# A change to a kernel

A Trainium2 kernel in raw Bass. Each change is traced through the code before it is run; then its result is given, and at the end why.

## The inputs

From the reference program:

~~~python
kernel_name = 'mk_gnn_resnorm_d1_gnn_r8_4e3f2a'
~~~

The reference program's inputs, by name, type and shape:

~~~text
x: float32 [1250, 768]
src: int32 [20000]
dst: int32 [20000]
L0_gnn_W1: float32 [768, 2048]
L0_gnn_att_src1: float32 [4, 512]
L0_gnn_att_dst1: float32 [4, 512]
L0_gnn_b1: float32 [2048]
L0_gnn_W2: float32 [2048, 768]
L0_gnn_att_src2: float32 [1, 768]
L0_gnn_att_dst2: float32 [1, 768]
L0_gnn_b2: float32 [768]
~~~

## The kernel

This version passes the check below. Parts that the changes do not touch are left out, as marked.

~~~python
from contextlib import ExitStack
import concourse.bass as bass
from concourse import mybir
F32 = mybir.dt.float32
F32R = mybir.dt.float32r
BF16 = mybir.dt.bfloat16
U16 = mybir.dt.uint16
I32 = mybir.dt.int32
ALU = mybir.AluOpType
ACT = mybir.ActivationFunctionType
AX = mybir.AxisListType
RMAX = bass.bass_isa.ReduceOp.max
N = 1250
E = 20000
B = 125
NB = N // B
PAIRS = E // (2 * B)
D = 768
H = 4
HC = 512
KD = D // 128
# ... lines 22 to 24 left out
DH = D // 2
SLOPE = 0.2
UP = 1 / SLOPE - 1
EPS = 1e-5
MASKED = -1.0e30
BANK = 512
BB = 4
CW = BB * B
TCH = [(0, BB), (BB, 2 * BB), (2 * BB, NB)]
SLOTS = 4
# ... lines 35 to 56 stand in the diff
            return ctx.enter_context(nc.semaphore(name))
        cursor = [((nc.sbuf_base + 31) // 32) * 32]
        top = [cursor[0]]
        def sb(name, shape, dt):
            size = 1
            for s in shape[1:]:
                size *= s
            size *= {F32: 4, F32R: 4, I32: 4, BF16: 2, U16: 2}[dt]
            t = nc.alloc_sbuf_tensor_at(name, shape, dt, offset=cursor[0])
            cursor[0] += ((size + 31) // 32) * 32
            top[0] = max(top[0], cursor[0])
            return t
        C = sb("counts", [B, NB, N], U16)
# ... lines 70 to 90 left out
        mhalf = sb("mhalf", [B, 1], F32)
        base0 = cursor[0]
        W1hi = sb("W1hi", [128, KD, HC], F32R)
        W1lo = sb("W1lo", [128, KD, HC], F32R)
        w1raw = sb("w1raw", [128, KD, HC], F32)
        hhi = sb("hhi", [B, NB, HC], F32R)
        hlo = sb("hlo", [B, NB, HC], F32R)
        base1 = cursor[0]
        cursor[0] = base1 - 2 * NB * HC * 4
        xall = sb("xall", [B, NB, D], F32)
# ... lines 101 to 106 stand in the diff
        walo = sb("walo", [128, KD, 2 * H], F32R)
        junk_w = sb("junk_w", [128, 2, HC], BF16)
        dst_i = sb("dst_i", [PAIRS, 2, B], I32)
        src_i = sb("src_i", [PAIRS, 2, B], I32)
        dst_f = sb("dst_f", [PAIRS, 2, B], F32)
        src_f = sb("src_f", [PAIRS, 2, B], F32)
        blk_lo = sb("blk_lo", [PAIRS, NB], F32)
        blk_hi = sb("blk_hi", [PAIRS, NB], F32)
        pairid = sb("pairid", [PAIRS, 1], F32)
        pairrv = sb("pairrv", [PAIRS, 1], F32)
# ... lines 117 to 123 left out
        live_late = cursor[0]
# ... lines 125 to 129 left out
        rng_i = sb("rng_i", [1, 5, NB], I32)
        cursor[0] = base1
        PThi = sb("PThi", [B, 2, NB, B], F32R)
        PTlo = sb("PTlo", [B, 2, NB, B], F32R)
        xr = sb("xr", [128, 2, 2, KD * B], F32R)
        b1row = sb("b1row", [B, HID], F32)
        vbuf = sb("vbuf", [B, 2, HC], F32)
        ebuf = sb("ebuf", [B, 2, HC], F32)
        arow = sb("arow", [B, H, N], F32)
        assert cursor[0] - N * 4 >= base1 + 2 * NB * KD * B * 4
# ... lines 140 to 145 stand in the diff
        h2f = sb("h2f", [B, NB, D], F32)
        hThi = sb("hThi", [128, 2, KH, B], F32R)
        hTlo = sb("hTlo", [128, 2, KH, B], F32R)
        hblk = sb("hblk", [B, 2, HID], F32)
        a2row = sb("a2row", [B, 2, D], F32)
        w2raw = sb("w2raw", [128, 3, D], F32)
        a2junk = sb("a2junk", [B, 2, D], BF16)
        cursor[0] = base0
        h2hi = sb("h2hi", [B, NB, D], F32R)
        h2lo = sb("h2lo", [B, NB, D], F32R)
# ... lines 156 to 159 left out
        assert cursor[0] <= base0 + 2 * KC * D * 4
        cursor[0] = base0 + 2 * KC * D * 4 + NB * D * 4
        y = sb("y", [B, NB, D], F32)
        b2row = sb("b2row", [B, D], F32)
        xres = sb("xres", [B, 2, D], F32)
        nbr2 = sb("nbr2", [B, N], BF16)
        assert top[0] <= nc.sbuf_usable_end, (top[0], nc.sbuf_usable_end)
        PS = ctx.enter_context(nc.psum_tensor("ps", [128, 8, BANK], F32))
        ld_edges = sem("ld_edges")
        ld_x = [sem(f"ld_x{i}") for i in range(NB // XL)]
# ... lines 170 to 178 stand in the diff
        ld_w2 = [sem(f"ld_w2{i}") for i in range(3)]
        ld_b2 = sem("ld_b2")
        ld_xres = [sem(f"ld_xres{i}") for i in range(2)]
        out_stored = sem("out_stored")
        consts = sem("consts")
        consts_v = sem("consts_v")
        edges_f = sem("edges_f")
        ecol_ps = sem("ecol_ps")
        ecol_sb = sem("ecol_sb")
        plan = sem("plan")
        keys_red = sem("keys_red")
        ranges = sem("ranges")
# ... lines 191 to 196 stand in the diff
        h_lo = sem("h_lo")
        mm_done = sem("mm_done")
        wa_done = sem("wa_done")
        wa_hi = sem("wa_hi")
        wa_lo = sem("wa_lo")
        zeroed = sem("zeroed")
        oh_done = sem("oh_done")
        sq_done = sem("sq_done")
        ohd_done = sem("ohd_done")
        oh_free = sem("oh_free")
        c_done = sem("c_done")
# ... lines 208 to 252 left out
        def count_bank(s, c):
            return PS[0:B, 2 + 3 * s + c, 0:(TCH[c][1] - TCH[c][0]) * B]
        def x_banks(s):
            return (0, 5, 2)[s]
        block = ctx.enter_context(nc.Block())
        def edge_steps(eng, b):
            return (eng.value_load(rng_i[0:1, 0, b:b + 1], min_val=0, max_val=PAIRS - 2),
                    eng.value_load(rng_i[0:1, 1, b:b + 1], min_val=1, max_val=QUADS),
                    eng.value_load(rng_i[0:1, 2, b:b + 1], min_val=0, max_val=NB * QUADS))
        def at_pair(first, i, v):
            return nc.s_assert_within(first + 2 * i + v, 0, PAIRS - 1,
                                      skip_runtime_bounds_check_because="a block's steps end at the last pair")
        def act_relu(act, s, buf, row, up_dst):
            act.activation(buf[:, s, :], row, ACT.Relu, scale=UP, bias=up_dst).then_inc(z_done, 1)
        def pool_add(pool, g, s, buf, row):
            pool.wait_ge(z_done, g + 1)
            pool.tensor_tensor(buf[:, s, :], buf[:, s, :], row, ALU.add).then_inc(e_done, 1)
# ... lines 270 to 274 left out
        def act_split(act, g, s, hi):
            act.wait_ge(t_done, g + 1)
            act.activation(hi[:, s, 0:8, :].rearrange("p (a b) n -> p a (b n)", a=2),
                           PS[0:B, 2:4, 0:4 * B], ACT.Copy)
            act.activation(hi[:, s, 8:10, :].rearrange("p b n -> p (b n)"),
                           PS[0:B, 4, 0:2 * B], ACT.Copy).then_inc(pt_hi, 1)
        def dve_max(dve, g, b, row, scr, dcol):
# ... lines 282 to 288 left out
            dve.scalar_tensor_tensor(mneg[:], mx[:], -1.0, dcol, ALU.mult, ALU.subtract).then_inc(m_neg, 1)
# ... lines 290 to 304 left out
        def dve_split(dve, g, s, hi, lo):
            dve.wait_ge(pt_hi, g + 1)
            dve.tensor_tensor(lo[:, s, 0:8, :].rearrange("p (a b) n -> p a (b n)", a=2), PS[0:B, 2:4, 0:4 * B],
                              hi[:, s, 0:8, :].bitcast(F32).rearrange("p (a b) n -> p a (b n)", a=2), ALU.subtract)
            dve.tensor_tensor(lo[:, s, 8:10, :].rearrange("p b n -> p (b n)"), PS[0:B, 4, 0:2 * B],
                              hi[:, s, 8:10, :].bitcast(F32).rearrange("p b n -> p (b n)"), ALU.subtract
                              ).then_inc(pt_lo, 1)
        def pe_transpose(pe, g, s, buf):
            for bank, (lo, hi) in enumerate(TCH):
                for b in range(lo, hi):
                    t = pe.transpose(PS[0:B, 2 + bank, (b - lo) * B:(b - lo + 1) * B],
                                     buf[:, s, b * B:(b + 1) * B], ident[0:B, 0:B])
            t.then_inc(t_done, 1)
        @block.sync
        def _(sp):
            sp.dma_start(dst_i[:], dst.rearrange("(p u e) -> p u e", u=2, e=B)).then_inc(ld_edges, 16)
            sp.dma_start(src_i[:], src.rearrange("(p u e) -> p u e", u=2, e=B)).then_inc(ld_edges, 16)
            for i in range(NB // XL):
                sp.dma_start(xall[:, XL * i:XL * (i + 1), :], x[XL * i * B:XL * (i + 1) * B, :]
                             .rearrange("(b p) d -> p b d", p=B)).then_inc(ld_x[i], 16)
            def load_w1(h):
# ... lines 326 to 343 stand in the diff
                if n >= 3:
                    sp.wait_ge(wa_done, H * (n - 2))
                sp.dma_start(w1raw[:, 2 * (n % 3):2 * (n % 3) + 2, :],
                             W1[128 * (n // 2):128 * (n // 2) + 128, bass.ts(n % 2, 2 * HC)]
                             .rearrange("p (a c) -> p a c", a=2)).then_inc(ld_wk[n % 3], 16)
            sp.wait_ge(wa_done, 2 * H * KD)
# ... lines 350 to 382 stand in the diff
                sp.wait_ge(hid_stored[i], 16 * H * NB // 2)
            def load_w2(c):
                if c >= 3:
                    sp.wait_ge(w2_hi, c - 2)
                    sp.wait_ge(w2_lo, c - 2)
                sp.dma_start(w2raw[:, c % 3, :], W2[128 * c:128 * c + 128, :]).then_inc(ld_w2[c % 3], 16)
            def load_hb(b, s):
                if not (isinstance(b, int) and b < 2):
                    sp.wait_ge(ht_ps, 2 * b - 2)
# ... lines 392 to 400 left out
            with sp.Fori(1, NB // 2) as k:
# ... lines 402 to 405 left out
            def load_xres(b, s):
                if not (isinstance(b, int) and b < 2):
# ... lines 408 to 415 left out
            with sp.Fori(1, NB // 2) as k:
# ... lines 417 to 423 left out
        def _(pool):
# ... lines 425 to 433 left out
                      allow_small_or_imprecise_dtypes=True).then_inc(consts, 1)
            pool.iota(pairrv[:], [[1, 1]], base=PAIRS, channel_multiplier=-1,
                      allow_small_or_imprecise_dtypes=True).then_inc(consts, 1)
            pool.wait_ge(consts, 7)
            pool.affine_select(out=ident[:], in_=ident[:], compare_op=ALU.not_equal, fill=1.0, base=0,
                               pattern=[[-1, 128]], channel_multiplier=1).then_inc(consts, 1)
            pool.wait_ge(plan, 6)
            pool.partition_all_reduce(keyr[:], key[:], PAIRS, RMAX).then_inc(keys_red, 1)
            def split_w1(h, k):
# ... lines 443 to 460 stand in the diff
            for j in range(4):
                pool_add(pool, H * NB + j, j % 2, prow2, arow2[:])
            def step2(j, s):
                pow_var(j, s)
                if not isinstance(j, int):
                    pool_add(pool, H * NB + j + 4, s, prow2, arow2[:])
# ... lines 467 to 479 stand in the diff
                act.wait_ge(mm_done, 2 * NB * h + j + 1)
                act.activation(hhi[:, bass.ds(j, 1), :].rearrange("p o c -> p (o c)"), PS[0:B, s, :], ACT.Copy
                               ).then_inc(h_hi, 1)
            def clear(b):
                if b >= 2:
                    act.wait_ge(c_done, b - 1)
                act.activation(PS[0:B, 2 + 3 * (b % 2):5 + 3 * (b % 2), 0:CW],
                               zero[:].rearrange("p (o n) -> p o n", o=1).broadcast_to([B, 3, CW]), ACT.Copy
                               ).then_inc(zeroed, 1)
            def one_hots(b):
                first, count, before = edge_steps(act, b)
                with act.Fori(0, count) as i:
# ... lines 492 to 504 left out
            def counts_out(b):
                last = act.value_load(rng_i[0:1, 4, b:b + 1], min_val=SLOTS + DSLOTS, max_val=SLOTS * NB * QUADS + DSLOTS)
                act.wait_ge(oh_free, last)
                s = b % 2
                act.activation(C[:, b, 0:2 * CW].rearrange("p (a n) -> p a n", a=2),
                               PS[0:B, 2 + 3 * s:4 + 3 * s, 0:CW], ACT.Copy)
                act.activation(C[:, b, 2 * CW:N], count_bank(s, 2), ACT.Copy).then_inc(c_done, 1)
            def row_out(to, set_):
                p = 2 + 3 * set_
                act.activation(to[:, 0:2 * CW].rearrange("p (a n) -> p a n", a=2), PS[0:B, p:p + 2, 0:CW], ACT.Copy)
# ... lines 515 to 543 stand in the diff
                elif what == "scores":
                    if b == 0:
                        split_h(0, NB - 3, 1)
                    for c in (range(2) if b == 0 else (2,)):
                        act.wait_ge(rows_ps, c + 1)
                        act.activation(rows[:, TCH[c][0] * B:TCH[c][1] * B],
                                       PS[0:2 * H, c % 2, 0:(TCH[c][1] - TCH[c][0]) * B], ACT.Copy).then_inc(rows_sb, 1)
                    if b == 1:
                        act.wait_ge(al_ps, 1)
                        act.activation(al[:], PS[0:B, 1, 0:2 * H * NB].rearrange("p (b v) -> p v b", v=2 * H), ACT.Copy
                                       ).then_inc(al_sb, 1)
                        counts_out(NB - 2)
            def scores(h, b, s):
                act_relu(act, s, prow, arow[:, H - 1 - h, :], al_up[:, h, bass.ds(b, 1)])
# ... lines 558 to 564 stand in the diff
            scores(0, 0, 0)
            scores(0, 1, 1)
            counts_out(NB - 1)
            act_exp(act, 0, 0, prow)
            act_exp(act, 1, 1, prow)
            split_h(0, NB - 2, 0)
            split_h(0, NB - 1, 1)
            for h in range(1, H):
                act.wait_ge(bc_ps, h + 1)
                row_out(arow[:, H - 1 - h, :], h % 2).then_inc(bc_sb, 1)
# ... lines 575 to 578 left out
            act_exp(act, 2, 0, prow)
            for h in range(H):
                def step(j, s):
                    g = NB * h + j
                    more = lambda n: not (h == H - 1 and isinstance(j, int) and j + n >= NB)
                    nxt = lambda n: (h + 1, j + n - NB) if isinstance(j, int) and j + n >= NB else (h, j + n)
                    if more(3):
                        act_exp(act, g + 3, 1 - s, prow)
                    last = isinstance(j, int) and j == NB - 1
                    if more(2) and not last:
                        act.wait_ge(mm_done, 2 * NB * h + NB + j + 1)
                        act_split(act, g + 2, s, PThi)
                    act.wait_ge(v_done, g + 1)
                    if not (isinstance(j, int) and j < 2 and h == 0):
                        act.wait_ge(hid_stored[s], stored(h, j, s))
                    act.activation(ebuf[:, s, :], vbuf[:, s, :], ACT.Relu, scale=-1.0).then_inc(neg_done, 1)
                    act.wait_ge(neg_done, g + 1)
# ... lines 596 to 601 stand in the diff
                def stored(h, j, s):
                    return 16 * (NB // 2) * h + 8 * (j - s)
                def split_w1_of(h1, k):
                    if isinstance(k, int) and k == 0:
                        act.wait_ge(ld_w1, 16 * (h1 + 1))
                        act.wait_ge(mm_done, 2 * NB * (h1 - 1) + NB)
# ... lines 608 to 614 stand in the diff
                if not (isinstance(b, int) and b == 0):
                    act.wait_ge(h2_ps, n - 1)
                act.wait_ge(ht_ps, n + 1)
                act.activation(hThi[:, half, :, :].rearrange("p (a k) n -> p a (k n)", a=2),
                               PS[:, 4 + 2 * half:6 + 2 * half, 0:4 * B], ACT.Copy).then_inc(ht_hi, 1)
            def h2_out(b, s):
                act.wait_ge(h2_ps, 2 * b + 2)
                act.activation(h2f[:, bass.ds(b, 1), :].rearrange("p o (a n) -> p (o a) n", a=2),
                               PS[0:B, 2 * s:2 * s + 2, 0:DH], ACT.Copy).then_inc(h2_sb, 1)
            split_hT(0, 0, 0)
            for c in range(KC):
                act.wait_ge(ld_w2[c % 3], 16 * (c // 3 + 1))
                act.activation(W2hi[:, c, :], w2raw[:, c % 3, :], ACT.Copy).then_inc(w2_hi, 1)
# ... lines 628 to 633 left out
            steps(act, NB, 2, 2, lambda b, s: h2_step(b, s) if not (isinstance(b, int) and b == NB - 1) else h2_out(b, s))
            act.wait_ge(h2_ps, 2 * NB)
            act.wait_ge(h2_sb, NB)
            def split_h2(b, s):
                act.activation(h2hi[:, bass.ds(b, 1), :], h2f[:, bass.ds(b, 1), :], ACT.Copy).then_inc(h2_hi, 1)
# ... lines 639 to 646 left out
            act.activation(al2_up[:], al2[:, 1, :], ACT.Copy, scale=UP).then_inc(up_sb, 1)
# ... lines 648 to 653 left out
            with act.Fori(1, NB // 2) as k:
# ... lines 655 to 660 left out
            def step2(j, s):
                g = G2 + j
                more = lambda n: not (isinstance(j, int) and j + n >= NB)
# ... lines 664 to 671 left out
            steps(act, NB, 0, 4, step2)
        @block.vector
        def _(dve):
# ... lines 675 to 693 left out
            dve.tensor_copy(ecol[:].rearrange("p a n -> p (a n)"), PS[0:B, 7, 0:4 * PAIRS]).then_inc(ecol_sb, 1)
# ... lines 695 to 698 left out
            dve.tensor_tensor(rng_f[:, 1, :], keyr[0:1, 0:NB], rng_f[:, 3, :], ALU.subtract).then_inc(plan, 1)
# ... lines 700 to 709 left out
            dve.tensor_scalar(rng_f[:, 2, :], rng_f[:, 1, :], -2.0, float(PAIRS), ALU.mult, ALU.add
                              ).then_inc(plan, 1)
            dve.wait_ge(plan, 13)
            dve.tensor_tensor(rng_f[:, 0, :], rng_f[:, 2, :], rng_f[:, 3, :], ALU.min).then_inc(plan, 1)
            dve.wait_ge(plan, 14)
            dve.tensor_tensor_scan(rng_f[:, 3, :], ones1[:], rng_f[:, 1, :], 0.0, ALU.mult, ALU.add
                                   ).then_inc(plan, 1)
            dve.wait_ge(plan, 15)
            dve.tensor_tensor(rng_f[:, 2, :], rng_f[:, 3, :], rng_f[:, 1, :], ALU.subtract)
            dve.tensor_scalar(rng_f[:, 4, :], rng_f[:, 3, :], float(SLOTS), float(DSLOTS), ALU.mult, ALU.add
# ... lines 720 to 734 stand in the diff
                                  hhi[:, bass.ds(j, 1), :].bitcast(F32).rearrange("p o c -> p (o c)"),
                                  ALU.subtract).then_inc(h_lo, 1)
            def fold(n):
                k, half = n // 2, n % 2
                dve.wait_ge(ld_wk[n % 3], 16 * (n // 3 + 1))
                for i, v in enumerate((2 * half, H + 2 * half, 2 * half + 1, H + 2 * half + 1)):
                    if 4 * n + i >= 2:
                        dve.wait_ge(wa_done, 4 * n + i - 1)
                    dve.tensor_tensor_reduce(out=junk_w[:, i % 2, :], in0=w1raw[:, 2 * (n % 3) + i // 2, :],
                                             in1=attr[:, v, :], scale=1.0, scalar=0.0, op0=ALU.mult, op1=ALU.add,
                                             accum_out=wa_f[:, k, v:v + 1]).then_inc(wa_done, 1)
            def one_hots(b):
                first, count, before = edge_steps(dve, b)
                with dve.Fori(0, count) as i:
# ... lines 749 to 751 left out
                        for u in range(2):
                            oh = dve.tensor_scalar(oh_src[:, 2 * v + u, :], colid[:], ecol[:, 2 + u, bass.ds(pair, 1)], None,
                                                   ALU.is_equal)
                        oh.then_inc(oh_done, 1)
            dve.wait_ge(ranges, 1)
            dve.wait_ge(ecol_sb, 1)
            for what, b in PROLOGUE:
                if what == "counts":
                    one_hots(b)
# ... lines 761 to 767 stand in the diff
                elif what == "fold":
                    fold(b)
                    if b == 2 * KD - 1:
                        dve.wait_ge(wa_hi, 1)
# ... lines 772 to 778 stand in the diff
            maxima(0, 0)
            maxima(0, 1)
            split_h(0, NB - 2, 0)
            split_h(0, NB - 1, 1)
            dve_counts(dve, 0, 0, 0, prow)
            dve_counts(dve, 1, 1, 1, prow)
            maxima(0, 2)
            dve_split(dve, 0, 0, PThi, PTlo)
            maxima(0, 3)
            dve_counts(dve, 2, 2, 0, prow)
            dve_split(dve, 1, 1, PThi, PTlo)
            dve.wait_ge(c_done, NB)
            dve.wait_ge(bc_sb, H)
            dve.wait_ge(ld_b1, 16)
            for h in range(H):
                def step(j, s):
                    g = NB * h + j
                    more = lambda n: not (h == H - 1 and isinstance(j, int) and j + n >= NB)
                    at = lambda n: j + n - NB if isinstance(j, int) and j + n >= NB else j + n
                    dve.wait_ge(mm_done, 2 * NB * h + NB + j + 1)
                    dve.wait_ge(d_done, g + 1)
                    dve.scalar_tensor_tensor(vbuf[:, s, :], PS[0:B, s, :], rden[:, bass.ds(g, 1)],
                                             b1row[:, h * HC:(h + 1) * HC], ALU.mult, ALU.add).then_inc(v_done, 1)
                    if h == 0 and not isinstance(j, int):
                        maxima(0, j + 4)
                    if h + 1 < H and isinstance(j, int) and 6 <= j < 9:
                        maxima(h + 1, j - 6)
                    if more(3):
                        dve_counts(dve, g + 3, at(3), 1 - s, prow)
                    last = isinstance(j, int) and j == NB - 1
                    if more(2) and not last:
# ... lines 810 to 813 left out
                steps(dve, NB, 0, 4, step)
                if h + 1 < H:
                    def make(j, s):
                        split_h(h + 1, j, s)
                        if not (isinstance(j, int) and j >= NB - 3):
                            maxima(h + 1, j + 3)
                    steps(dve, NB, 0, 4, make)
                    dve_split(dve, NB * (h + 1) + 1, 1, PThi, PTlo)
            def split_hT(n, half):
                dve.wait_ge(ht_hi, n + 1)
                dve.tensor_tensor(hTlo[:, half, :, :].rearrange("p (a k) n -> p a (k n)", a=2),
                                  PS[:, 4 + 2 * half:6 + 2 * half, 0:4 * B],
                                  hThi[:, half, :, :].bitcast(F32).rearrange("p (a k) n -> p a (k n)", a=2),
                                  ALU.subtract).then_inc(ht_lo, 1)
            split_hT(0, 0)
            for c in range(KC):
                dve.wait_ge(w2_hi, c + 1)
                dve.tensor_tensor(W2lo[:, c, :], w2raw[:, c % 3, :], W2hi[:, c, :].bitcast(F32), ALU.subtract
# ... lines 832 to 835 left out
            def scores2(b, s):
                dve.wait_ge(h2_sb, b + 1)
                if not (isinstance(b, int) and b == 0):
# ... lines 839 to 847 left out
            steps(dve, NB, 2, 2, lambda b, s: h2_step(b, s) if not (isinstance(b, int) and b == NB - 1) else scores2(b, s))
# ... lines 849 to 851 left out
            def split_h2(b, s):
                dve.wait_ge(h2_hi, b + 1)
                dve.tensor_tensor(h2lo[:, bass.ds(b, 1), :], h2f[:, bass.ds(b, 1), :],
                                  h2hi[:, bass.ds(b, 1), :].bitcast(F32), ALU.subtract).then_inc(h2_lo, 1)
# ... lines 856 to 863 left out
            with dve.Fori(1, NB // 2) as k:
# ... lines 865 to 871 left out
            def step2(j, s):
                g = G2 + j
                more = lambda n: not (isinstance(j, int) and j + n >= NB)
# ... lines 875 to 877 left out
                banks = PS[0:B, 0:2, 0:DH] if s == 0 else PS[0:B, 5:7, 0:DH]
# ... lines 879 to 894 left out
                for a in range(2):
                    last = dve.bn_stats(bnst[:, a, :], y1[:, a * DH:(a + 1) * DH])
                last.then_inc(y_st, 1)
# ... lines 898 to 905 left out
                dve.tensor_scalar(y1, y1, mv[:, 0:1],
                                  rstd[:, bass.ds(j, 1)], ALU.subtract, ALU.mult).then_inc(y_done, 1)
            def xres_loaded(j, s):
                return 8 * (j - s) + 16
            steps(dve, NB, 0, 4, step2)
        @block.tensor
        def _(pe):
            pe.wait_ge(consts, 8)
            pe.wait_ge(edges_f, 2)
            for n in range(4):
                t = pe.transpose(PS[0:B, 7, n * PAIRS:(n + 1) * PAIRS], (dst_f, src_f)[n // 2][:, n % 2, :],
                                 ident[0:PAIRS, 0:PAIRS])
            t.then_inc(ecol_ps, 1)
# ... lines 919 to 928 stand in the diff
                                     xall[:, j, k * 128:(k + 1) * 128],
                                     ident[0:B, 0:B])
                t.then_inc(xt_ps, 1)
            def products(dst, parts, start, stop):
                (ahi, alo), (bhi, blo) = parts
                pe.matmul(dst, ahi, bhi, start=start, stop=False)
                pe.matmul(dst, ahi, blo, start=False, stop=False)
                return pe.matmul(dst, alo, bhi, start=False, stop=stop)
            def h_block(j):
                if j == 0:
                    pe.wait_ge(xt_lo, NB)
                    pe.wait_ge(w1_hi, KD)
                    pe.wait_ge(w1_lo, KD)
                if j >= 2:
                    pe.wait_ge(h_lo, j - 1)
                for k in range(KD):
                    t = products(PS[0:B, j % 2, :], ((xahi[:, k, j, :], xalo[:, k, j, :]), (W1hi[:, k, :], W1lo[:, k, :])),
                                 k == 0, k == KD - 1)
                t.then_inc(mm_done, 1)
            def counts(b):
                s = b % 2
                pe.wait_ge(zeroed, b + 1)
                t = pe.matmul(PS[0:B, 2 + 3 * s + b // BB, (b % BB) * B:(b % BB + 1) * B], ident_b[0:B, 0:B],
# ... lines 952 to 955 left out
                with pe.Fori(0, count) as i:
# ... lines 957 to 966 left out
            def score_rows(c):
                lo, hi = TCH[c]
                for k in range(KD):
                    t = products(PS[0:2 * H, c % 2, 0:(hi - lo) * B],
                                 ((wahi[:, k, :], walo[:, k, :]), (xahi[:, k, lo:hi, :].rearrange("p b n -> p (b n)"),
                                   xalo[:, k, lo:hi, :].rearrange("p b n -> p (b n)"))),
                                 k == 0, k == KD - 1)
                t.then_inc(rows_ps, 1)
            def spread(col, set_):
                for b in range(NB):
                    t = pe.matmul(PS[0:B, 2 + 3 * set_ + b // BB, (b % BB) * B:(b % BB + 1) * B],
# ... lines 978 to 981 left out
            for what, b in PROLOGUE:
                if what == "counts":
                    counts(b)
                elif what == "x":
                    pe.wait_ge(ecol_sb, 1)
                    for j in range(NB):
                        transpose_x(j, j % 3)
                elif what == "h":
                    h_block(b)
                elif what == "scores" and b == 0:
# ... lines 992 to 996 left out
                elif what == "scores":
# ... lines 998 to 1000 left out
                    for j in range(NB):
                        t = pe.transpose(PS[0:B, 1, 2 * H * j:2 * H * (j + 1)], rows[:, j * B:(j + 1) * B],
# ... lines 1003 to 1005 left out
                    pe.wait_ge(c_done, NB - 1)
# ... lines 1007 to 1009 left out
            pe.wait_ge(c_done, NB)
# ... lines 1011 to 1016 left out
            pe_transpose(pe, 0, 0, prow)
            for h in range(H):
                def step(j, s):
                    g = NB * h + j
                    if not (h == H - 1 and isinstance(j, int) and j == NB - 1):
                        pe.wait_ge(pc_done, g + 2)
                        pe.wait_ge(pt_lo, g + 1)
                        pe_transpose(pe, g + 1, 1 - s, prow)
                    else:
                        pe.wait_ge(pt_lo, g + 1)
                    if isinstance(j, int) and j < 2:
                        pe.wait_ge(h_lo, NB * (h + 1))
                    else:
                        pe.wait_ge(v_done, g - 1)
                    for b in range(NB):
                        t = products(PS[0:B, s, :], ((PThi[:, s, b, :], PTlo[:, s, b, :]), (hhi[:, b, :], hlo[:, b, :])),
                                     b == 0, b == NB - 1)
                    t.then_inc(mm_done, 1)
                steps(pe, NB, 2, 2, step)
# ... lines 1036 to 1047 stand in the diff
                                          (W1hi[:, k, :], W1lo[:, k, :])), k == 0, k == KD - 1)
                        t.then_inc(mm_done, 1)
                    steps(pe, NB, 2, 0, make)
            pe.wait_ge(v_done, H * NB)
            def transpose_h(b, s, half):
                if half == 0:
                    pe.wait_ge(ld_hb[s], 8 * (b - s) + 16)
                if not (isinstance(b, int) and b == 0):
                    pe.wait_ge(ht_lo, 2 * b + half - 1)
                for k in range(KH):
                    t = pe.transpose(PS[:, 4 + 2 * half + k // 4, (k % 4) * B:(k % 4 + 1) * B],
                                     hblk[:, s, (half * KH + k) * 128:(half * KH + k + 1) * 128], ident[0:B, 0:B])
                t.then_inc(ht_ps, 1)
            def mm_half(b, s, half):
                pe.wait_ge(ht_lo, 2 * b + half + 1)
                for k in range(KH):
                    c = half * KH + k
                    if isinstance(b, int) and b == 0:
                        pe.wait_ge(w2_lo, c + 1)
                    for a in range(2):
                        t = products(PS[0:B, 2 * s + a, 0:DH],
# ... lines 1069 to 1074 left out
            def h2_block(b, s):
                if not (isinstance(b, int) and b < 2):
                    pe.wait_ge(h2_sb, b - 1)
                mm_half(b, s, 0)
                if not (isinstance(b, int) and b == NB - 1):
                    transpose_h(b + 1, 1 - s, 0)
                mm_half(b, s, 1)
                if not (isinstance(b, int) and b == NB - 1):
                    transpose_h(b + 1, 1 - s, 1)
            steps(pe, NB, 2, 2, h2_block)
# ... lines 1085 to 1091 left out
            def step2(j, s):
                g = G2 + j
                if not (isinstance(j, int) and j == NB - 1):
# ... lines 1095 to 1099 left out
                if not (isinstance(j, int) and j < 2):
                    pe.wait_ge(y_b, j - 1)
                for b in range(NB):
                    if isinstance(j, int) and j == 0:
                        pe.wait_ge(h2_lo, b + 1)
                    for a in range(2):
                        t = products(PS[0:B, 5 * s + a, 0:DH],
# ... lines 1107 to 1110 left out
            steps(pe, NB, 2, 2, step2)
_INS = ["x", "src", "dst", "L0_gnn_W1", "L0_gnn_att_src1", "L0_gnn_att_dst1", "L0_gnn_b1",
        "L0_gnn_W2", "L0_gnn_att_src2", "L0_gnn_att_dst2", "L0_gnn_b2"]
def kernel(**inputs):
# ... lines 1115 to 1120 left out
    for name in _INS:
        a = _np.ascontiguousarray(inputs[name])
        arrays[f"in_{name}"] = a
        args.append(nc.dram_tensor(f"in_{name}", a.shape, _mybir.dt.from_np(a.dtype), kind="ExternalInput").ap())
    args.append(nc.dram_tensor("out_0", (N, D), F32, kind="ExternalOutput").ap())
# ... lines 1126 to 1128 left out
~~~

## The check

Each version is built for the chip and then run in the instruction-level simulator with its race detector on. The run must end, and the outputs must be finite and agree with the reference within bounds. A version can fail by a data race, a semaphore race, a deadlock, NaN or inf, wrong values, a read of memory that it has not written, or a refusal by the build. The simulator fills memory that was never written with NaN and refuses most reads of bytes that still belong to an earlier tile. The race detector takes semaphore waits and drains, with what follows from them, as order. Queue order serves between TensorE's matmuls and transposes, except in the row-tile case below; on another engine it does not order a compute instruction's write after an earlier compute instruction's read, whatever the distance. It also counts as data races, when nothing orders them, two engines on one PSUM bank and 32-partition quadrant, reads included; two matmuls from different row tiles of one tiling mode into one bank and quadrant; and two Pool instructions in which different Q7 cores both read or both write the same 16 partitions, the cores being counted from each operand's start partition. A wait on an engine's compute instruction covers its earlier compute instructions. Most reads of SBUF or PSUM bytes last written under another tensor's name are refused, padding included.

## Change 1, to the kernel above

~~~diff
--- before.py
+++ after.py
@@ -35,22 +35,23 @@
 DSLOTS = 2 * SLOTS
 QUADS = PAIRS // 2
 XL = 2
-def steps(eng, n, front, back, body, m=2):
+XR = 5
+def steps(eng, n, front, back, body):
     for j in range(front):
-        body(j, j % m)
+        body(j, j % 2)
     if n - back > front:
-        with eng.Fori(front // m, (n - back) // m) as k:
-            for u in range(m):
-                body(m * k + u, u)
+        with eng.Fori(front // 2, (n - back) // 2) as k:
+            for u in range(2):
+                body(2 * k + u, u)
     for j in range(n - back, n):
-        body(j, j % m)
-PROLOGUE = ([("counts", 0), ("x", 0), ("counts", 1), ("h", 0), ("fold", 0), ("counts", 2), ("h", 1), ("fold", 1), ("fold", 2)]
+        body(j, j % 2)
+PROLOGUE = ([("counts", 0), ("counts", 1), ("x", 0), ("h", 0), ("fold", 0), ("counts", 2), ("h", 1), ("fold", 1), ("fold", 2)]
             + [("counts", 3), ("h", 2), ("fold", 3), ("fold", 4), ("counts", 4), ("h", 3), ("fold", 5), ("fold", 6)]
             + [("counts", 5), ("h", 4), ("fold", 7), ("fold", 8), ("counts", 6), ("h", 5), ("fold", 9)]
             + [("counts", 7), ("h", 6), ("fold", 10), ("counts", 8), ("h", 7), ("fold", 11)]
             + [("scores", 0), ("scores", 1), ("counts", 9)])
 def gat_kernel(nc, x, src, dst, W1, as1, ad1, b1, W2, as2, ad2, b2, out):
-    xT_d = nc.dram_tensor("xT_scratch", (NB, 128, 2, KD * B), F32, kind="Internal").ap()
+    xT_d = nc.dram_tensor("xT_scratch", (NB, 128, KD * B), F32, kind="Internal").ap()
     hid_d = nc.dram_tensor("hidden_scratch", (N, HID), F32, kind="Internal").ap()
     with ExitStack() as ctx:
         def sem(name):
@@ -101,6 +102,9 @@
         cursor[0] = base1
         xahi = sb("xahi", [128, KD, NB, B], F32R)
         xalo = sb("xalo", [128, KD, NB, B], F32R)
+        base_attr = cursor[0]
+        xt_raw = sb("xt_raw", [128, XR, KD * B], F32)
+        cursor[0] = base_attr
         attr = sb("attr", [128, 2 * H, HC], F32)
         wa_f = sb("wa_f", [128, KD, 2 * H], F32)
         wahi = sb("wahi", [128, KD, 2 * H], F32R)
@@ -140,6 +144,7 @@
         prow = sb("prow", [B, 2, N], F32)
         nbr = sb("nbr", [B, N], BF16)
         assert cursor[0] <= live_late
+        xf = sb("xf", [128, 2, KD * B], F32)
         cursor[0] = base0
         W2hi = sb("W2hi", [128, KC, D], F32R)
         W2lo = sb("W2lo", [128, KC, D], F32R)
@@ -170,9 +175,9 @@
         ld_w1 = sem("ld_w1")
         ld_att = sem("ld_att")
         ld_wk = [sem(f"ld_wk{i}") for i in range(3)]
-        xT_stored = sem("xT_stored")
+        xT_stored = [sem(f"xT_stored{i}") for i in range(XR)]
         ld_b1 = sem("ld_b1")
-        ld_xr = [sem(f"ld_xr{i}") for i in range(2)]
+        ld_xf = [sem(f"ld_xf{i}") for i in range(2)]
         hid_stored = [sem(f"hid_stored{i}") for i in range(2)]
         ld_hb = [sem(f"ld_hb{i}") for i in range(2)]
         ld_a2 = sem("ld_a2")
@@ -191,6 +196,9 @@
         xt_ps = sem("xt_ps")
         xt_hi = sem("xt_hi")
         xt_lo = sem("xt_lo")
+        xt_raw_done = sem("xt_raw_done")
+        xr_hi = sem("xr_hi")
+        xr_lo = sem("xr_lo")
         w1_hi = sem("w1_hi")
         w1_lo = sem("w1_lo")
         h_hi = sem("h_hi")
@@ -326,18 +334,16 @@
                 sp.dma_start(w1raw[:], W1[:, h * HC:(h + 1) * HC].rearrange("(k p) c -> p k c", p=128)
                              ).then_inc(ld_w1, 16)
             load_w1(0)
+            for j in range(NB):
+                sp.wait_ge(xt_raw_done, j + 1)
+                sp.dma_start(xT_d[j], xt_raw[:, j % XR, :]).then_inc(xT_stored[j % XR], 16)
+            for i in range(XR):
+                sp.wait_ge(xT_stored[i], 16 * (NB // XR))
+            sp.wait_ge(xt_lo, NB)
             sp.dma_start(attr[:, 0:H, :], as1.rearrange("(o h) c -> o h c", o=1).broadcast_to([128, H, HC])
                          ).then_inc(ld_att, 16)
             sp.dma_start(attr[:, H:2 * H, :], ad1.rearrange("(o h) c -> o h c", o=1).broadcast_to([128, H, HC])
                          ).then_inc(ld_att, 16)
-            def store_xT(j, s):
-                sp.wait_ge(xt_hi, j + 1)
-                sp.wait_ge(xt_lo, j + 1)
-                sp.dma_start(xT_d[bass.ds(j, 1), :, 0, :].rearrange("o p (k n) -> (o p) k n", k=KD),
-                             xahi[:, :, bass.ds(j, 1), :].bitcast(F32).rearrange("p k o n -> p k (o n)")).then_inc(xT_stored, 16)
-                sp.dma_start(xT_d[bass.ds(j, 1), :, 1, :].rearrange("o p (k n) -> (o p) k n", k=KD),
-                             xalo[:, :, bass.ds(j, 1), :].bitcast(F32).rearrange("p k o n -> p k (o n)")).then_inc(xT_stored, 16)
-            steps(sp, NB, 0, 0, store_xT)
             sp.wait_ge(w1_hi, KD)
             sp.wait_ge(w1_lo, KD)
             for n in range(2 * KD):
@@ -350,33 +356,31 @@
             load_w1(1)
             sp.wait_ge(rows_ps, 3)
             sp.wait_ge(mm_done, NB)
-            sp.wait_ge(xT_stored, 32 * NB)
             sp.dma_start(b1row[:], b1.rearrange("(o n) -> o n", o=1).broadcast_to([B, HID])).then_inc(ld_b1, 16)
-            def load_xr(h, j, s):
+            def load_xf(h, j, s):
                 if not (h == 1 and isinstance(j, int) and j < 2):
-                    sp.wait_ge(mm_done, slot_free(h, j))
-                sp.dma_start(xr[:, s, :, :].bitcast(F32), xT_d[bass.ds(j, 1), :, :, :].rearrange("o p t n -> p (o t) n")
-                             ).then_inc(ld_xr[s], 16)
-            def slot_free(h, j):
-                if isinstance(j, int) and j < 2:
-                    return 20 * (h - 1) + NB - 2 + j + 1
-                return 20 * h + j - 1
+                    sp.wait_ge(xr_lo, NB * (h - 1) + j - 1)
+                sp.dma_start(xf[:, s, :], xT_d[bass.ds(j, 1), :, :].rearrange("o p n -> p (o n)")).then_inc(ld_xf[s], 16)
             def store_hid(h, j, s):
                 sp.wait_ge(hid_done, NB * h + j + 1)
                 sp.dma_start(hid_d[bass.ds(j * B, B), h * HC:(h + 1) * HC], ebuf[:, s, :]).then_inc(hid_stored[s], 16)
             for h in range(H):
                 if h + 1 < H:
-                    load_xr(h + 1, 0, 0)
-                    load_xr(h + 1, 1, 1)
-                steps(sp, NB, 0, 0, lambda j, s: store_hid(h, j, s))
+                    load_xf(h + 1, 0, 0)
+                    load_xf(h + 1, 1, 1)
+                def head(j, s):
+                    store_hid(h, j, s)
+                    if h + 1 < H and isinstance(j, int):
+                        load_xf(h + 1, 2 + s, s)
+                steps(sp, NB, 0, 2, head)
+                if h + 1 < H:
+                    with sp.Fori(2, NB // 2) as k:
+                        for u in range(2):
+                            load_xf(h + 1, 2 * k + u, u)
                 if h + 2 < H:
                     sp.wait_ge(w1_hi, KD * (h + 2))
                     sp.wait_ge(w1_lo, KD * (h + 2))
                     load_w1(h + 2)
-                if h + 1 < H:
-                    with sp.Fori(1, NB // 2) as k:
-                        for u in range(2):
-                            load_xr(h + 1, 2 * k + u, u)
             sp.wait_ge(mm_done, 2 * H * NB)
             sp.wait_ge(v_done, H * NB)
             for i in range(2):
@@ -443,18 +447,29 @@
                 pool.wait_ge(w1_hi, KD * h + k + 1)
                 pool.tensor_tensor(W1lo[:, bass.ds(k, 1), :], w1raw[:, bass.ds(k, 1), :],
                                    W1hi[:, bass.ds(k, 1), :].bitcast(F32), ALU.subtract).then_inc(w1_lo, 1)
+            def split_x(h, j, s):
+                pool.wait_ge(xr_hi, NB * (h - 1) + j + 1)
+                pool.tensor_tensor(xr[:, s, 1, :], xf[:, s, :], xr[:, s, 0, :].bitcast(F32), ALU.subtract).then_inc(xr_lo, 1)
             for k in range(KD):
                 split_w1(0, k)
             for j in range(4):
                 pool_add(pool, j, j % 2, prow, arow[:, H - 1, :])
             for h in range(H):
                 def step(j, s):
-                    if not (h == H - 1 and isinstance(j, int) and j + 4 >= NB):
+                    last = isinstance(j, int) and j == NB - 1
+                    if not last and not (h == H - 1 and isinstance(j, int) and j + 4 >= NB):
                         nh = h + 1 if isinstance(j, int) and j + 4 >= NB else h
                         pool_add(pool, NB * h + j + 4, s, prow, arow[:, H - 1 - nh, :])
                     if h + 1 < H and not (isinstance(j, int) and j >= KD):
                         split_w1(h + 1, j)
+                    if h + 1 < H and isinstance(j, int) and j in (KD, KD + 1):
+                        split_x(h + 1, j - KD, s)
                 steps(pool, NB, 0, 4, step)
+                if h + 1 < H:
+                    with pool.Fori(1, NB // 2) as k:
+                        for u in range(2):
+                            split_x(h + 1, 2 * k + u, u)
+                    pool_add(pool, NB * (h + 1) + 3, 1, prow, arow[:, H - 2 - h, :])
             def pow_var(b, s):
                 pool.wait_ge(y_var, b + 1)
                 pool.tensor_tensor(rstd[:, bass.ds(b, 1)], vpe[:], mhalf[:], ALU.pow).then_inc(y_pow, 1)
@@ -467,13 +482,19 @@
             steps(pool, NB, 0, 4, step2)
         @block.scalar
         def _(act):
-            def split_xT(j, s):
+            def copy_xT(j):
                 act.wait_ge(xt_ps, j + 1)
-                p = x_banks(s)
-                act.activation(xahi[:, 0:4, bass.ds(j, 1), :].rearrange("p k o n -> p k (o n)"),
-                               PS[:, p, 0:4 * B].rearrange("p (k n) -> p k n", k=4), ACT.Copy)
-                act.activation(xahi[:, 4:6, bass.ds(j, 1), :].rearrange("p k o n -> p k (o n)"),
-                               PS[:, p + 1, 0:2 * B].rearrange("p (k n) -> p k n", k=2), ACT.Copy).then_inc(xt_hi, 1)
+                if j >= XR:
+                    act.wait_ge(xT_stored[j % XR], 16 * (j // XR))
+                    act.wait_ge(xt_lo, j - XR + 1)
+                p, r = x_banks(j % 3), j % XR
+                act.activation(xt_raw[:, r, 0:4 * B], PS[:, p, 0:4 * B], ACT.Copy)
+                act.activation(xt_raw[:, r, 4 * B:KD * B], PS[:, p + 1, 0:2 * B], ACT.Copy).then_inc(xt_raw_done, 1)
+            def split_x(h, j, s):
+                act.wait_ge(ld_xf[s], 16 * (NB // 2) * (h - 1) + 8 * (j - s) + 16)
+                if not (isinstance(j, int) and j < 2):
+                    act.wait_ge(mm_done, 2 * NB * h + j - 1)
+                act.activation(xr[:, s, 0, :], xf[:, s, :], ACT.Copy).then_inc(xr_hi, 1)
             def split_w1(k):
                 act.activation(W1hi[:, bass.ds(k, 1), :], w1raw[:, bass.ds(k, 1), :], ACT.Copy).then_inc(w1_hi, 1)
             def split_h(h, j, s):
@@ -515,29 +536,28 @@
                 return act.activation(to[:, 2 * CW:N], count_bank(set_, 2), ACT.Copy)
             act.wait_ge(consts, 8)
             clear(0)
+            act.wait_ge(ecol_sb, 1)
+            clear(1)
             act.wait_ge(ranges, 1)
-            act.wait_ge(ecol_sb, 1)
             for what, b in PROLOGUE:
                 if what == "counts":
                     one_hots(b)
-                    if b == 1:
-                        act.wait_ge(ld_w1, 16)
-                        for k in range(KD):
-                            split_w1(k)
                     if 2 <= b < NB - 1:
                         split_h(0, b - 2, b % 2)
-                    if b == 0:
-                        counts_out(0)
-                    elif 2 <= b < NB - 1:
+                    if b < 2:
+                        counts_out(b)
+                    elif 3 <= b < NB - 1:
                         counts_out(b - 1)
                         clear(b + 1)
                 elif what == "x":
-                    steps(act, NB, 3, 1, split_xT, 3)
-                    act.wait_ge(xt_hi, NB)
-                    act.wait_ge(xt_lo, NB)
-                    act.wait_ge(ecol_sb, 1)
-                    clear(1)
+                    for j in range(NB):
+                        copy_xT(j)
+                    act.wait_ge(ld_w1, 16)
+                    for k in range(KD):
+                        split_w1(k)
+                    act.wait_ge(xt_raw_done, NB)
                     clear(2)
+                    clear(3)
                 elif what == "fold" and b == 2 * KD - 1:
                     act.wait_ge(wa_done, 2 * H * KD)
                     act.activation(wahi[:], wa_f[:], ACT.Copy).then_inc(wa_hi, 1)
@@ -558,7 +578,6 @@
             act.wait_ge(al_sb, 1)
             act.activation(al_up[:], al[:, H:2 * H, :], ACT.Copy, scale=UP).then_inc(up_sb, 1)
             act.wait_ge(bc_ps, 1)
-            act.wait_ge(xT_stored, 32 * NB)
             row_out(arow[:, H - 1, :], 0).then_inc(bc_sb, 1)
             act.wait_ge(up_sb, 1)
             act.wait_ge(bc_sb, 1)
@@ -596,6 +615,8 @@
                     act.activation(ebuf[:, s, :], ebuf[:, s, :], ACT.Exp, scale=-1.0).then_inc(ex_done, 1)
                     if h + 1 < H and not (isinstance(j, int) and j >= KD):
                         split_w1_of(h + 1, j)
+                    if h + 1 < H and isinstance(j, int) and j in (KD, KD + 1):
+                        split_x(h + 1, j - KD, s)
                     if more(4) and not last:
                         act.wait_ge(t_done, g + 3)
                         scores(nxt(4)[0], nxt(4)[1], s)
@@ -608,7 +629,11 @@
                     split_w1(k)
                 steps(act, NB, 2, 4, step)
                 if h + 1 < H:
-                    steps(act, NB, 0, 0, lambda j, s: split_h(h + 1, j, s))
+                    def make(j, s):
+                        if not (isinstance(j, int) and j >= NB - 2):
+                            split_x(h + 1, j + 2, s)
+                        split_h(h + 1, j, s)
+                    steps(act, NB, 0, 2, make)
                     act_split(act, NB * (h + 1) + 1, 1, PThi)
                     scores(h + 1, 3, 1)
             def split_hT(n, b, half):
@@ -720,15 +745,12 @@
                               ).then_inc(plan, 1)
             dve.wait_ge(plan, 16)
             dve.tensor_copy(rng_i[:], rng_f[:]).then_inc(ranges, 1)
-            def split_xT(j, s):
+            def split_xT(j):
+                dve.wait_ge(xt_raw_done, j + 1)
+                raw = xt_raw[:, j % XR, :].rearrange("p (k n) -> p k n", k=KD)
+                dve.tensor_copy(xahi[:, :, j, :], raw).then_inc(xt_hi, 1)
                 dve.wait_ge(xt_hi, j + 1)
-                p = x_banks(s)
-                dve.tensor_tensor(xalo[:, 0:4, bass.ds(j, 1), :].rearrange("p k o n -> p k (o n)"), PS[:, p, 0:4 * B].rearrange("p (k n) -> p k n", k=4),
-                                  xahi[:, 0:4, bass.ds(j, 1), :].bitcast(F32).rearrange("p k o n -> p k (o n)"),
-                                  ALU.subtract)
-                dve.tensor_tensor(xalo[:, 4:6, bass.ds(j, 1), :].rearrange("p k o n -> p k (o n)"), PS[:, p + 1, 0:2 * B].rearrange("p (k n) -> p k n", k=2),
-                                  xahi[:, 4:6, bass.ds(j, 1), :].bitcast(F32).rearrange("p k o n -> p k (o n)"),
-                                  ALU.subtract).then_inc(xt_lo, 1)
+                dve.tensor_tensor(xalo[:, :, j, :], raw, xahi[:, :, j, :].bitcast(F32), ALU.subtract).then_inc(xt_lo, 1)
             def split_h(h, j, s):
                 dve.wait_ge(h_hi, NB * h + j + 1)
                 dve.tensor_tensor(hlo[:, bass.ds(j, 1), :].rearrange("p o c -> p (o c)"), PS[0:B, s, :],
@@ -761,7 +783,8 @@
                     if 2 <= b < NB - 1:
                         split_h(0, b - 2, b % 2)
                 elif what == "x":
-                    steps(dve, NB, 3, 1, split_xT, 3)
+                    for j in range(NB):
+                        split_xT(j)
                     dve.wait_ge(ld_att, 32)
                 elif what == "scores" and b == 0:
                     split_h(0, NB - 3, 1)
@@ -772,7 +795,6 @@
                         dve.tensor_tensor(walo[:], wa_f[:], wahi[:].bitcast(F32), ALU.subtract).then_inc(wa_lo, 1)
             def maxima(h, b):
                 dve_max(dve, NB * h + b, b, arow[:, H - 1 - h, :], nbr, al[:, H + h, bass.ds(b, 1)])
-            dve.wait_ge(xT_stored, 32 * NB)
             dve.wait_ge(al_sb, 1)
             dve.wait_ge(bc_sb, 1)
             dve.wait_ge(c_done, 4)
@@ -919,10 +941,10 @@
             def transpose_x(j, s):
                 if j % XL == 0:
                     pe.wait_ge(ld_x[j // XL], 16)
-                if j == 2:
-                    pe.wait_ge(c_done, 1)
+                if j == 1:
+                    pe.wait_ge(c_done, 2)
                 if j >= 3:
-                    pe.wait_ge(xt_lo, j - 2)
+                    pe.wait_ge(xt_raw_done, j - 2)
                 p = x_banks(s)
                 for k in range(KD):
                     t = pe.transpose(PS[:, p + k // 4, (k % 4) * B:(k % 4 + 1) * B],
@@ -1036,12 +1058,11 @@
                 if h + 1 < H:
                     def make(j, s):
                         if isinstance(j, int) and j < 2:
-                            pe.wait_ge(w1_hi, KD * (h + 2))
                             pe.wait_ge(w1_lo, KD * (h + 2))
                             pe.wait_ge(v_done, NB * (h + 1) - 1 + j)
                         else:
                             pe.wait_ge(h_lo, NB * (h + 1) + j - 1)
-                        pe.wait_ge(ld_xr[s], 16 * (NB // 2) * h + 8 * (j - s) + 16)
+                        pe.wait_ge(xr_lo, NB * h + j + 1)
                         for k in range(KD):
                             t = products(PS[0:B, s, :],
                                          ((xr[:, s, 0, k * B:(k + 1) * B], xr[:, s, 1, k * B:(k + 1) * B]),
~~~

### Trace

**Step 1. The hunks in order.**
- `steps` loses `m`. `XR = 5` is new. `PROLOGUE` puts counts 1 before x. `xT_d` holds raw x transposed, 750 floats per partition.
- `xt_raw` is placed at `base_attr`, under `attr`. `xf` is placed after `nbr`, behind the `live_late` assert.
- Semaphores: `xT_stored` becomes five, `ld_xr` becomes `ld_xf`, and `xt_raw_done`, `xr_hi`, `xr_lo` are new.
- SP stores `xt_raw` slots, loads `attr` later, and runs `load_xf` in place of `load_xr`.
- Pool gains `split_x` and a moved `pool_add`.
- ACT gains `copy_xT` and `split_x`, and its `clear` and `counts_out` schedule changes.
- DVE `split_xT` reads SBUF. The `xT_stored` waits of ACT and DVE are gone.
- PE changes the waits in `transpose_x` and `make`.

**Step 2. PROLOGUE and PSUM.** Do the transposes meet the counts banks?
- x uses banks 0-1 (j%3=0), 5-6 (1) and 2-3 (2). Counts 0 uses 2-4 and counts 1 uses 5-7.
- `clear(1)` comes after `act.wait_ge(ecol_sb, 1)`, which frees bank 7.
- At j=1 PE waits `c_done` 2, so both count sets have been copied out. j=2 follows it.
- j=3 waits `xt_raw_done` 1, the copy of j=0; j=9 waits 7, the copy of j=6.
- `act.wait_ge(xt_raw_done, NB)` stands before `clear(2)` and `clear(3)`.
- `h_block(0)` waits `xt_lo` 10, which follows the last bank 0 copy through `xt_raw_done`.

The banks are ordered.

**Step 3. Count bookkeeping.** Is some `counts_out` or `clear` lost? Outs are 0 and 1 at b=0 and 1, none at b=2, then 2..7 at b=3..8, then 8 in scores and 9 afterwards. Clears are 0, 1, 2, 3, then 4..9. `clear(4)` at b=3 follows `counts_out(2)`. PE needs `zeroed` 3 for counts 2 and 4 for counts 3, and both exist. ACT, DVE and PE follow the same PROLOGUE, and no wait cycle appears.

**Step 4. The `xt_raw` ring.** Slot is j%5.
- j=5 waits `xT_stored[0]` 16 and `xt_lo` 1, so the store and the DVE readers of j=0 are done. j=9 waits `xT_stored[4]` 16 and `xt_lo` 5.
- DVE waits `xt_raw_done` j+1, copies to `xahi`, waits its own `xt_hi`, then subtracts. Since the DRAIN does not make a same-engine read-after-write safe (Trainium skill, VectorE), that wait is needed, and it is present.
- `xt_raw` takes 15000 bytes and `attr` 16384. `attr` is loaded after all five stores reach 32 and `xt_lo` reaches 10, so no reader remains.
- Each ring semaphore has one DMA in flight, so the counts are exact.

**Step 5. The `xr` and `xf` pipeline in the head loop.**
- `load_xf(2,0,0)` waits `xr_lo` 9, when block 8 of head 1 was subtracted. In head 1, j=2 waits 1 and j=9 waits 8.
- ACT waits `ld_xf[s]`: head 1 j=0 needs 16, j=8 needs 80; head 2 j=0 needs 96. Five loads per head and parity match.
- `xr` slot reuse waits `mm_done` 20h+j-1, the block j-2 of that head. For j<2 the ACT wait before `act_split` at step 6 already covers the previous head's blocks.
- Pool waits `xr_hi`; PE waits `xr_lo` j+1, which covers both halves. `w1_lo` covers `w1_hi`, since Pool waited for that.

Can it hang? SP loads 2 and 3 during its last two stores, Pool split blocks 0 and 1 at steps 6 and 7, and ACT splits j+2 before `split_h` j. Pool's Fori needs only `xr_hi`, and `pool_add` for block 3 comes after it, as does ACT's `scores(h + 1, 3, 1)`. No cycle.

**Step 6. Where `xf` lies.** Offsets from base1:
- `PThi`, `PTlo` 10016 each: 20032. `xr` 12000: 32032. `b1row` 8192: 40224. `vbuf`, `ebuf`: 48416. `arow` 20000: 68416. `prow` 10016: 78432. `nbr` 2528: 80960.
- `xf` 6000: 80960 to 86960, slot 1 from 83960.

The earlier phase has:
- `xahi`, `xalo` 30016 each: 60032. `attr` 16384: 76416. `wa_f`, `wahi`, `walo` 192 each: 76992. `junk_w` 2048: 79040.
- `dst_i`, `src_i`, `dst_f`, `src_f` 1024 each: 83136. `blk_lo`, `blk_hi` 64 each: 83264. `pairid`, `pairrv` 32 each: 83328.
- Then seven left-out lines, `live_late`, five more left-out lines, and `rng_i`.

So `xf` covers the last part of `dst_i`, the edge tensors, and 3632 bytes past 83328. The assert `cursor[0] <= live_late` runs before `xf` is placed and does not bound it.

**Step 7. What is alive when `xf` is first written?**
- SP issues `load_xf(1, 0, 0)` and `load_xf(1, 1, 1)` with no wait of their own, behind `rows_ps` 3 and `mm_done` NB.
- The edge tensors are dead: `ecol_sb` and `ranges` precede the counts.
- `rows` is not. ACT does `act.wait_ge(rows_ps, c + 1)` and then writes chunk 2 of `rows`, and PE reads it in the transposes into bank 1. Neither is ordered before the DMA.
- The one-hot buffers are in use late too. PROLOGUE ends in `("counts", 9)`, after both scores entries, and SP waits on no `c_done` or `oh_free`.
- `rng_i` is read by `edge_steps` for block 9 and by `counts_out(NB - 1)`.

**Step 8. Does the overlap exist?** The declarations of `rows` and the one-hot buffers are left out. If `rows` (5000 bytes) is among the seven lines after `pairrv`, small neighbours leave it inside `xf` slot 1. If those lines hold only key, range and other small tensors, `live_late` is near 84000 and `xf` runs about 3 KB into the tensors kept alive late. Safety needs another 3.6 KB of dead scratch there, with `rows` elsewhere. The name `live_late` and its assert show that what follows must survive into the `prow` phase. `prow` itself is written only after `al_sb`, a wait the SP load lacks.

**Step 9. Remaining places.** The removed `xT_stored` waits guarded `xahi` and `xalo` against PThi and arow writes; the stores now read `xt_raw`, and SP waited for them before `attr`. `xT_d` is read only after those stores. ACT's first `xr` write comes after `rows_ps` 3, the last PE read of `xahi` and `xalo`. ACT, Pool and DVE operands here are legal, and Pool touches no PSUM. Space: `xf` ends at base0+164784, while `nbr2` ends at base0+171488, so the top does not grow.

**Step 10. Weighing.** The ring, counts and head pipeline close. The one open place is the early DMA into `xf`, whose bytes run past the asserted limit. The forecast is a data race there, limited by the unseen declarations.

Verdict before the run: it fails with a data race (chance of passing: 40 in 100).

### Result

The version passed the check.

## Why change 1 passed

A near version failed with a data race:

~~~text
PsumBankConflict: PSUM bank conflict (core 0): Activation READ(ps) and the earlier DVE READ(ps) both use PSUM bank 1, partitions 0-31, and nothing orders them: the earlier instruction is DVE instruction #62 and engine Activation is only synchronized with DVE instructions through #61.
Prior Instruction I-3622 : DVE TensorCopy wait:S[xt_ps]>=1 out=[dt.float32@xt_raw_80_set+500:[[2250, 128], [1, 250]]] in=[dt.float32@ps_set+512:[[4096, 128], [1, 250]]]  update:S[raw_dve]++1
[cut]
~~~

From that version to this one (the hunks that bear on the fault; 7 others are left out):

~~~diff
--- before.py
+++ after.py
@@ -483,13 +483,12 @@
         @block.scalar
         def _(act):
-            def split_xT(j, s):
+            def copy_xT(j):
                 act.wait_ge(xt_ps, j + 1)
-                p = x_banks(s)
-                act.activation(xahi[:, 0:4, j, :], PS[:, p, 0:4 * B].rearrange("p (k n) -> p k n", k=4), ACT.Copy)
-                act.activation(xahi[:, 4:6, j, :], PS[:, p + 1, 0:2 * B].rearrange("p (k n) -> p k n", k=2), ACT.Copy
-                               ).then_inc(xt_hi, 1)
-                if j >= 3:
-                    act.wait_ge(xT_stored[s], 16 * (j // 3))
-                act.activation(xt_raw[:, s, 0:4 * B], PS[:, p, 0:4 * B], ACT.Copy).then_inc(raw_act, 1)
+                if j >= XR:
+                    act.wait_ge(xT_stored[j % XR], 16 * (j // XR))
+                    act.wait_ge(xt_lo, j - XR + 1)
+                p, r = x_banks(j % 3), j % XR
+                act.activation(xt_raw[:, r, 0:4 * B], PS[:, p, 0:4 * B], ACT.Copy)
+                act.activation(xt_raw[:, r, 4 * B:KD * B], PS[:, p + 1, 0:2 * B], ACT.Copy).then_inc(xt_raw_done, 1)
             def split_x(h, j, s):
                 act.wait_ge(ld_xf[s], 16 * (NB // 2) * (h - 1) + 8 * (j - s) + 16)
@@ -748,15 +746,10 @@
             dve.wait_ge(plan, 16)
             dve.tensor_copy(rng_i[:], rng_f[:]).then_inc(ranges, 1)
-            def split_xT(j, s):
-                dve.wait_ge(xt_ps, j + 1)
-                if j >= 3:
-                    dve.wait_ge(xT_stored[s], 16 * (j // 3))
-                p = x_banks(s)
-                dve.tensor_copy(xt_raw[:, s, 4 * B:KD * B], PS[:, p + 1, 0:2 * B]).then_inc(raw_dve, 1)
+            def split_xT(j):
+                dve.wait_ge(xt_raw_done, j + 1)
+                raw = xt_raw[:, j % XR, :].rearrange("p (k n) -> p k n", k=KD)
+                dve.tensor_copy(xahi[:, :, j, :], raw).then_inc(xt_hi, 1)
                 dve.wait_ge(xt_hi, j + 1)
-                dve.tensor_tensor(xalo[:, 0:4, j, :], PS[:, p, 0:4 * B].rearrange("p (k n) -> p k n", k=4),
-                                  xahi[:, 0:4, j, :].bitcast(F32), ALU.subtract)
-                dve.tensor_tensor(xalo[:, 4:6, j, :], PS[:, p + 1, 0:2 * B].rearrange("p (k n) -> p k n", k=2),
-                                  xahi[:, 4:6, j, :].bitcast(F32), ALU.subtract).then_inc(xt_lo, 1)
+                dve.tensor_tensor(xalo[:, :, j, :], raw, xahi[:, :, j, :].bitcast(F32), ALU.subtract).then_inc(xt_lo, 1)
             def split_h(h, j, s):
                 dve.wait_ge(h_hi, NB * h + j + 1)
@@ -952,6 +945,5 @@
                     pe.wait_ge(c_done, 2)
                 if j >= 3:
-                    pe.wait_ge(xt_lo, j - 2)
-                    pe.wait_ge(raw_act, j - 2)
+                    pe.wait_ge(xt_raw_done, j - 2)
                 p = x_banks(s)
                 for k in range(KD):
~~~

The easiest place to break was the evacuation of the x transposes. Near version: for j=0, `x_banks(0)` gives p=0. DVE, after only `dve.wait_ge(xt_ps, j + 1)`, copies `PS[:, p + 1, 0:2 * B]` to `xt_raw`. ACT, also after only `xt_ps`, reads the same bank 1 for `xahi[:, 4:6, j, :]`. The message names DVE I-3622 and an Activation read of bank 1; that ACT copy is likely the partner, since its other printed transpose reads for j=0 use bank 0.

The rule is in the message and in the Trainium skill's PSUM page: two engines on one bank and quadrant need an order, two reads included.

The passing version leaves ACT as the only reader. Both copies go to `xt_raw`, the second increments `xt_raw_done`, and DVE waits `dve.wait_ge(xt_raw_done, j + 1)` and splits from SBUF. PE reuses banks after `pe.wait_ge(xt_raw_done, j - 2)`. Ring slots are protected by `xT_stored[j % XR]` and `act.wait_ge(xt_lo, j - XR + 1)`.

The early `xf` load is held by `sp.wait_ge(mm_done, NB)` behind the ACT writes of `rows` and the `al` transposes that read it. Whether `spread` reads `rows` later, and what lies past `live_late`, is not printed; the pass shows only that the checker found nothing there.

On a chip. No chip run of this version is shown, and a pass in the simulator leaves that open.

The trace in hindsight. Step 7 went wrong. It said of the `rows` write and the PE transposes that "Neither is ordered before the DMA". It took `mm_done` NB as unrelated to them without locating block 9. The last h block's result stays in bank 1 until `split_h(0, NB - 1, 1)`, which ACT issues after the `al` copy out of bank 1. Block 9 must therefore follow the `al` transposes, or they would overwrite it. Its `mm_done` increment covers those earlier PE reads, and they followed the ACT writes of `rows`. So SP's wait orders both.

Step 8 then built a forecast on possible placements; the passing version does not show that second-order fault for the one-hot buffers or `rng_i` either. The byte sums in step 6 recount correctly, but its reading of them slips: `dst_i` ends at 80064, so `xf`, from 80960, covers the last part of `src_i` and none of `dst_i`. Placement past the assert alone proves no live overlap.

Step 9 was also wrong to call `rows_ps` 3 the last PE read of `xahi` and `xalo`. Block 9 reads them later, after the `al` transposes. ACT's first `xr` write is safe because it waits for `ld_xf`, whose load SP issues after `mm_done` NB.

Step 2 checked PE against ACT, and step 4 the SBUF ring. Step 1 noted that DVE `split_xT` reads SBUF, but no step drew from it that ACT and DVE no longer share a PSUM bank here, the point that the near version's run turns on.

To carry over. When a PSUM evacuation is divided between ACT and DVE, check that their reads of the same bank are ordered, because a shared wait on the producer orders neither reader against the other. Before calling a DMA into reused SBUF unordered, work out which earlier PE instructions its semaphore wait already covers.
